# Ordering of the Pool engine's quadrant copies (keep_quadrants) against the Pool instructions around them

A Trainium2 kernel in raw Bass, reviewed for correctness before it was run.

## The reference

~~~python
import numpy as np
import jax
import jax.numpy as jnp
def _softmax(x, axis=-1):
    return jax.nn.softmax(x, axis=axis)
def _gelu(x):
    return jax.nn.gelu(x, approximate=True)
def _silu(x):
    return jax.nn.silu(x)
def _sigmoid(x):
    return jax.nn.sigmoid(x)
def _layernorm(x, axis=-1, eps=1e-5):
    m = jnp.mean(x, axis=axis, keepdims=True)
    v = jnp.var(x, axis=axis, keepdims=True)
    return (x - m) / jnp.sqrt(v + eps)
def _scatter_add(tgt, idx, src, axis=0):
    return tgt.at[idx].add(src)
def _segment_sum(src, seg, n):
    return jax.ops.segment_sum(src, seg, n)
kernel_name = 'mk_conv_seq_d1_conv_nhwc512_d904c1'
def setup_inputs(seed: int = 0):
    np.random.seed(seed)
    _w = jnp.asarray
    def _rec_inputs():
        import jax
        import jax.numpy as jnp
        _gk = jax.random.key(seed)
        x = 7.22e-05 + 1 * jax.random.normal(jax.random.fold_in(_gk, 1), (16, 32, 32, 512), jnp.float32)
        return x
    x = _rec_inputs()
    def _L0_conv_setup():
        import jax, jax.numpy as jnp
        import numpy as np
        N_HEADS = 8
        GROUPS = 32
        EPS = 1e-06
        def _group_norm(x, scale, bias):
            B, T, C = x.shape
            xg = x.reshape(B, T, GROUPS, C // GROUPS)
            mean = xg.mean(axis=(1, 3), keepdims=True)
            var = xg.var(axis=(1, 3), keepdims=True)
            xg = (xg - mean) * jax.lax.rsqrt(var + EPS)
            return xg.reshape(B, T, C) * scale + bias
        def _qkv_attention(qkv):
            bs, length, width = qkv.shape
            ch = width // (3 * N_HEADS)
            q, k, v = jnp.split(qkv, 3, axis=-1)
            scale = 1.0 / np.sqrt(np.sqrt(ch))
            q = (q * scale).reshape(bs * N_HEADS, length, ch)
            k = (k * scale).reshape(bs * N_HEADS, length, ch)
            v = v.reshape(bs * N_HEADS, length, ch)
            weight = jnp.einsum('btc,bsc->bts', q, k)
            weight = jax.nn.softmax(weight.astype(jnp.float32), axis=-1).astype(qkv.dtype)
            a = jnp.einsum('bts,bsc->btc', weight, v)
            return a.reshape(bs, length, -1)
        key = jax.random.key(seed)
        ks = jax.random.split(key, 4)
        B, H, W, C = (16, 32, 32, 512)
        x = jax.random.normal(ks[0], (B, H, W, C), dtype=jnp.float32)
        norm_scale = jnp.ones((C,), dtype=jnp.float32)
        norm_bias = jnp.zeros((C,), dtype=jnp.float32)
        qkv_w = jax.random.normal(ks[1], (C, 3 * C), dtype=jnp.float32) / np.sqrt(C)
        qkv_b = jax.random.normal(ks[2], (3 * C,), dtype=jnp.float32) * 0.02
        proj_w = jax.random.normal(ks[3], (C, C), dtype=jnp.float32) / np.sqrt(C)
        proj_b = jnp.zeros((C,), dtype=jnp.float32)
        return {'x': x, 'norm_scale': norm_scale, 'norm_bias': norm_bias, 'qkv_w': qkv_w, 'qkv_b': qkv_b, 'proj_w': proj_w, 'proj_b': proj_b}
    _L0_conv_all = _L0_conv_setup()
    _L0_conv_in = {k: v for k, v in _L0_conv_all.items() if k in ('norm_scale', 'norm_bias', 'qkv_w', 'qkv_b', 'proj_w', 'proj_b', )}
    del _L0_conv_all
    return {
        "x": x,
        "L0_conv_norm_scale": _L0_conv_in["norm_scale"],
        "L0_conv_norm_bias": _L0_conv_in["norm_bias"],
        "L0_conv_qkv_w": _L0_conv_in["qkv_w"],
        "L0_conv_qkv_b": _L0_conv_in["qkv_b"],
        "L0_conv_proj_w": _L0_conv_in["proj_w"],
        "L0_conv_proj_b": _L0_conv_in["proj_b"],
    }
def reference(x, L0_conv_norm_scale, L0_conv_norm_bias, L0_conv_qkv_w, L0_conv_qkv_b, L0_conv_proj_w, L0_conv_proj_b):
    import jax
    import jax.numpy as jnp
    def _L0_conv_ref(x, norm_scale, norm_bias, qkv_w, qkv_b, proj_w, proj_b):
        import jax, jax.numpy as jnp
        import numpy as np
        N_HEADS = 8
        GROUPS = 32
        EPS = 1e-06
        def _group_norm(x, scale, bias):
            B, T, C = x.shape
            xg = x.reshape(B, T, GROUPS, C // GROUPS)
            mean = xg.mean(axis=(1, 3), keepdims=True)
            var = xg.var(axis=(1, 3), keepdims=True)
            xg = (xg - mean) * jax.lax.rsqrt(var + EPS)
            return xg.reshape(B, T, C) * scale + bias
        def _qkv_attention(qkv):
            bs, length, width = qkv.shape
            ch = width // (3 * N_HEADS)
            q, k, v = jnp.split(qkv, 3, axis=-1)
            scale = 1.0 / np.sqrt(np.sqrt(ch))
            q = (q * scale).reshape(bs * N_HEADS, length, ch)
            k = (k * scale).reshape(bs * N_HEADS, length, ch)
            v = v.reshape(bs * N_HEADS, length, ch)
            weight = jnp.einsum('btc,bsc->bts', q, k)
            weight = jax.nn.softmax(weight.astype(jnp.float32), axis=-1).astype(qkv.dtype)
            a = jnp.einsum('bts,bsc->btc', weight, v)
            return a.reshape(bs, length, -1)
        b = x.shape[0]
        spatial = x.shape[1:-1]
        c = x.shape[-1]
        xf = x.reshape(b, -1, c)
        h = _group_norm(xf, norm_scale, norm_bias)
        qkv = h @ qkv_w + qkv_b
        h = _qkv_attention(qkv)
        h = h @ proj_w + proj_b
        return (xf + h).reshape(b, *spatial, c)
    def _gn(v, G=32, eps=1e-5):
        B_, H_, W_, C_ = v.shape
        g = v.reshape(B_, H_, W_, G, C_ // G)
        m = jnp.mean(g, axis=(1, 2, 4), keepdims=True)
        s = jnp.var(g, axis=(1, 2, 4), keepdims=True)
        return ((g - m) / jnp.sqrt(s + eps)).reshape(v.shape)
    def _ln_c(v, eps=1e-6):
        m = jnp.mean(v, axis=-1, keepdims=True)
        s = jnp.var(v, axis=-1, keepdims=True)
        return (v - m) / jnp.sqrt(s + eps)
    def _ln_t(v, eps=1e-5):
        m = jnp.mean(v, axis=-1, keepdims=True)
        s = jnp.var(v, axis=-1, keepdims=True)
        return (v - m) / jnp.sqrt(s + eps)
    def _to_tokens(v):
        B_, H_, W_, C_ = v.shape
        return v.reshape(B_, H_ * W_, C_)
    def _from_tokens(t, like):
        return t.reshape(like.shape)
    x = _L0_conv_ref(x, L0_conv_norm_scale, L0_conv_norm_bias, L0_conv_qkv_w, L0_conv_qkv_b, L0_conv_proj_w, L0_conv_proj_b)
    return x
_drawn_inputs = setup_inputs
def setup_inputs(seed=0):
    import zlib
    import numpy as np
    out = dict(_drawn_inputs(seed))
    spreads = {'L0_conv_norm_scale': (1.0, 0.6),
     'L0_conv_norm_bias': (0.0, 0.1),
     'L0_conv_proj_b': (0.0, 0.1)}
    factors = {'L0_conv_qkv_b': 8.0}
    for name, (base, spread) in spreads.items():
        noise = np.random.default_rng([zlib.crc32(name.encode()), seed]).standard_normal(out[name].shape)
        drawn = base * np.exp(spread * noise) if base else spread * noise
        out[name] = jnp.asarray(drawn.astype(out[name].dtype))
    for name, factor in factors.items():
        out[name] = (out[name] * factor).astype(out[name].dtype)
    return out
~~~

## The kernel before

This version failed with a data race:

~~~text
RaceCondition: Serialization hazard (Pool instruction with Q7 core 2 reading SBUF partitions 32-47 then Pool instruction with Q7 core 0 reading SBUF partitions 32-47): the earlier instruction is Pool instruction #48 and engine Pool is only synchronized with Pool instructions through #46 when the current instruction issues; two Q7 cores both reading, or both writing, the same 16 SBUF partitions at the same time can corrupt data and hang the Pool engine (seen on trn2 hardware). Make the Pool engine wait for the earlier instruction's completion before it issues the current one.
Earlier instruction:
I-44380 :  PL TensorCopy wait:S[inv_ready]>=1 out=[dt.float32@inv_wide_set:[[256, 128], [1, 256]]] in=[dt.float32@inv_sum_set:[[8, 128], [1, 4], [0, 64]]]  update:S[inv_widened]++1
Current instruction:
I-44383 :  PL TensorCopy out=[dt.float32@probs_t0_set+132096:[[4096, 32], [1, 1024]]] in=[dt.float32@turned0_set+132096:[[4096, 32], [1, 1024]]]  update:S[kept_pool]++1
~~~

~~~python
from contextlib import ExitStack
import concourse.bass as bass
from concourse import mybir
F32 = mybir.dt.float32
F32R = mybir.dt.float32r
ALU = mybir.AluOpType
ACT = mybir.ActivationFunctionType
AX = mybir.AxisListType
P = 128
BATCHES, TOKENS, C = 16, 1024, 512
BLOCKS = TOKENS // P
CH = 64
CHUNKS = C // CH
NPOS = P * CHUNKS
KT = C // P
GROUP = C // 32
EPS = 1e-6
SPB = BLOCKS * CHUNKS
N_SLOTS = BATCHES * SPB
N_BLOCKS = BATCHES * BLOCKS
N_HALVES = 2 * N_BLOCKS
N_PAIRS = N_BLOCKS // 2
PPB = BLOCKS // 2
Q = 32
QUADS = P // Q
HALF = 4
TURN_STEPS = [4, 8, 12, 20, 24, 28, 36, 40]
STAT_STEPS = [8, 12, 20, 24, 28, 36, 40, 42]
AGGREGATE_SLOT = 42
GROUP_MEAN_SLOT = 44
GROUP_VAR_SLOT = 46
LARGE = {0: [("v", 0), ("v", 1)], 4: [("proj", 0), ("qk", 0), ("qk", 1)],
         8: [("qk", 2), ("qk", 3), ("qk", 4), ("qk", 5)], 12: [("qk", 6), ("proj", 1), ("qk", 7)]}
QK_TILES = [0, 1, 4, 5, 2, 3, 6, 7]
START_TILES = [4, 5, 6, 7, 0, 1, 2, 3]
SMALL_BEFORE = 2
MOVE_LAG = 4
KEEP_LAG = 6
SPREAD_LAG = 8
ATTEND_LAG = 10
EVAC_LAG = 12
def within(n, count):
    return 0 <= n < count
def before_start(b):
    return b == -1
def at_least(engine, sem, count):
    if count > 0:
        engine.wait_ge(sem, count)
def group_product(k):
    return {GROUP_MEAN_SLOT: 0, GROUP_VAR_SLOT: 1}.get(k)
def ring_of(i, parity):
    return 1 + parity if i else 0
def both_of(parity):
    return slice(0, 2) if parity == 0 else slice(0, 3, 2)
def attention_block(nc, x, norm_scale, norm_bias, qkv_w, qkv_b, proj_w, proj_b, out):
    x_t = x.rearrange("b h w c -> b (h w) c").rearrange("b (n t) c -> b n t c", t=P)
    out_t = out.rearrange("b h w c -> b (h w) c").rearrange("b (n t) c -> b n t c", t=P)
    with ExitStack() as ctx:
        def sb(name, shape, dt=F32):
            return ctx.enter_context(nc.sbuf_tensor(name, shape, dt))
        def ps(name, shape):
            return ctx.enter_context(nc.psum_tensor(name, shape, F32))
        def sem(name):
            return ctx.enter_context(nc.semaphore(name))
        w_hi = sb("w_hi", [P, KT, 3 * C], F32R)
        w_lo = sb("w_lo", [P, KT, 3 * C], F32R)
        pw_hi = sb("pw_hi", [P, KT, C], F32R)
        pw_lo = sb("pw_lo", [P, KT, C], F32R)
        xt_sb = sb("xt_sb", [P, PPB, KT, 2 * P])
        h_hi = sb("h_hi", [P, KT, 2 * P], F32R)
        h_lo = sb("h_lo", [P, KT, 2 * P], F32R)
        x_res = sb("x_res", [P, C])
        x_next = sb("x_next", [P, C])
        q_hi = [sb(f"qh_{n}", [P, 3, CHUNKS // 2, P], F32R) for n in "eo"]
        q_lo = [sb(f"ql_{n}", [P, 3, CHUNKS // 2, P], F32R) for n in "eo"]
        k_hi = sb("kh", [P, 3, CHUNKS // 2, P], F32R)
        k_lo = sb("kl", [P, 3, CHUNKS // 2, P], F32R)
        v_sb = sb("v", [P, 3, C])
        staged = [sb(f"staged{i}", [P, 2, 2 * P]) for i in range(2)]
        probs = [sb(f"probs{i}", [P, NPOS]) for i in range(2)]
        turned = [sb(f"turned{i}", [P, QUADS, HALF * CHUNKS * Q]) for i in range(2)]
        probs_t = [sb(f"probs_t{i}", [P, QUADS, HALF * CHUNKS * Q]) for i in range(2)]
        attn_hi = sb("attn_hi", [P, 2, 2 * P], F32R)
        attn_lo = sb("attn_lo", [P, 2, 2 * P], F32R)
        attn = sb("attn", [P, 2 * P])
        v_bias = sb("v_bias", [P, C])
        p_bias = sb("p_bias", [P, C])
        ident = sb("ident", [P, P])
        group_avg = sb("group_avg", [P, P])
        qk_bias = sb("qk_bias", [P, 2 * KT])
        n_scale = sb("n_scale", [P, KT])
        n_bias = sb("n_bias", [P, KT])
        bn = sb("bn", [P, KT, BLOCKS, 6])
        mv = sb("mv", [P, KT, 2])
        gmv = sb("gmv", [P, KT, 2])
        dmean = sb("dmean", [P, KT])
        dsq = sb("dsq", [P, KT])
        gvar = sb("gvar", [P, KT])
        rstd = sb("rstd", [P, KT])
        mean_a = sb("mean_a", [P, KT])
        half_neg = sb("half_neg", [P, KT])
        x_mul = sb("x_mul", [P, KT])
        x_add = sb("x_add", [P, KT])
        neg_max = sb("neg_max", [P, 4])
        row_sum = sb("row_sum", [P, 2, HALF])
        inv_sum = sb("inv_sum", [P, 2, HALF])
        inv_wide = sb("inv_wide", [P, HALF * CH])
        w_stage = [probs_t[t // 2][:, :, :].rearrange("p a f -> p (a f)")[:, (t % 2) * 3 * C:(t % 2 + 1) * 3 * C]
                   for t in range(KT)]
        pw_stage = [probs_t[t // 2][:, :, :].rearrange("p a f -> p (a f)")[:, 6 * C + (t % 2) * C:6 * C + (t % 2 + 1) * C]
                    for t in range(KT)]
        x_start = [turned[0][:, n, :] for n in range(PPB)]
        s_ps = [ps(f"s_ps{i}", [P, NPOS]) for i in range(2)]
        c_ps = [ps(f"c_ps{i}", [P, C]) for i in range(2)]
        pv_ps = [ps(f"pv_ps{i}", [P, 2, 2 * P]) for i in range(2)]
        w_loaded = [sem(f"w_loaded{i}") for i in range(3)]
        pw_loaded = sem("pw_loaded")
        const_loaded = sem("const_loaded")
        wide_loaded = sem("wide_loaded")
        const_made = sem("const_made")
        w_rounded = sem("w_rounded")
        w_ready = sem("w_ready")
        bias_scaled = sem("bias_scaled")
        pool_chain = sem("pool_chain")
        x_loaded = sem("x_loaded")
        stored = sem("stored")
        x_start_loaded = [sem(f"x_start_loaded{i}") for i in range(PPB)]
        xs_loaded = sem("xs_loaded")
        xt_turned = sem("xt_turned")
        bn_done = sem("bn_done")
        aggregated = sem("aggregated")
        mean_off = sem("mean_off")
        group_full = sem("group_full")
        group_taken = sem("group_taken")
        affine_ready = sem("affine_ready")
        xt_normed = sem("xt_normed")
        h_rounded = sem("h_rounded")
        h_split = sem("h_split")
        affine_step = sem("affine_step")
        residual_ready = sem("residual_ready")
        qk_full = sem("qk_full")
        qk_staged = sem("qk_staged")
        qk_rounded = sem("qk_rounded")
        qk_ready = sem("qk_ready")
        v_full = sem("v_full")
        v_ready = sem("v_ready")
        scores_full = sem("scores_full")
        max_ready = sem("max_ready")
        probs_ready = sem("probs_ready")
        probs_turned = sem("probs_turned")
        kept_act = sem("kept_act")
        kept_pool = sem("kept_pool")
        moved = [[sem(f"moved{i}{n}") for n in range(QUADS)] for i in range(2)]
        inv_ready = sem("inv_ready")
        inv_widened = sem("inv_widened")
        inv_full = sem("inv_full")
        inv_taken = sem("inv_taken")
        pv_done = sem("pv_done")
        attn_scaled = sem("attn_scaled")
        attn_rounded = sem("attn_rounded")
        attn_ready = sem("attn_ready")
        proj_full = sem("proj_full")
        out_ready = sem("out_ready")
        def attended_pair(b, k):
            return PPB * b + k // 16
        def made_pair(b, k):
            return PPB * b + k // 16 + 1
        def qk_tile(b, n):
            return START_TILES[n] if before_start(b) else QK_TILES[n]
        def proj_block(b, k, n):
            return BLOCKS * b + 2 * (k // 16) - 2 + n
        def xt_pair(b, k):
            return PPB * b + k // 16 + 2
        def half_at(b, k, lag):
            return 2 * BLOCKS * b + (k - lag) // HALF
        units = [(k, i) for k in range(0, SPB, HALF) for i in range(len(LARGE[k % 16]))]
        small_ps = s_ps[0][:, 0:C]
        def bank(k, i):
            return c_ps[units.index((k, i)) % 2]
        def emptied(b, k, i):
            kind, n = LARGE[k % 16][i]
            if kind == "proj":
                h = proj_block(b, k, n)
                return within(h, N_BLOCKS), out_ready, h + 1
            if kind == "qk":
                g = made_pair(b, k)
                return within(g, N_PAIRS), qk_staged, 2 * KT * g + n + 1
            g = attended_pair(b, k)
            return within(g, N_PAIRS), v_ready, 2 * g + n + 1
        def await_bank(pe, b, k, i):
            at = units.index((k, i))
            for back in range(2, 2 * len(units) + 1, 2):
                bb = b + (at - back) // len(units)
                if bb < -1:
                    return
                exists, taken, count = emptied(bb, *units[(at - back) % len(units)])
                if exists:
                    pe.wait_ge(taken, count)
                    return
        def group_product_taken(b, k):
            return group_taken, 2 * (b + 1) + group_product(k) + 1
        def batches(slot):
            for b in range(-1, BATCHES):
                for k in range(SPB):
                    slot(b, k)
            for k in range(16):
                slot(BATCHES, k)
        def in_steps(step):
            return lambda b, k: step(b, k) if k % 2 == 0 else None
        def load_x_start(queue, n):
            for z in range(QUADS):
                tiles = x_t[0, 2 * n:2 * n + 2, :, P * z:P * (z + 1)].rearrange("n (a i) c -> i (n a) c", i=Q)
                queue.dma_start(x_start[n][Q * z:Q * (z + 1), :].rearrange("p (m c) -> p m c", c=P), tiles
                                ).then_inc(x_start_loaded[n], 16)
        block = ctx.enter_context(nc.Block())
        @block.sync
        def _(sp):
            def load_weight_rows(sp, part, t):
                cols = slice(part * C, (part + 1) * C)
                for z in range(QUADS):
                    rows = qkv_w[P * z + Q * t:P * z + Q * (t + 1), cols]
                    sp.dma_start(w_stage[t][Q * z:Q * (z + 1), cols], rows).then_inc(w_loaded[part], 16)
            for n in range(2):
                load_x_start(sp, n)
            for part in (1, 0, 2):
                for t in range(KT):
                    load_weight_rows(sp, part, t)
            for t in range(KT):
                sp.dma_start(pw_stage[t], proj_w[t * P:(t + 1) * P, :]).then_inc(pw_loaded, 16)
            def load_x_tile(b, u):
                if within(b, BATCHES - 1):
                    at_least(sp, xt_turned, BLOCKS * (b + 1) + u)
                    for z in range(QUADS):
                        part = x_t[b + 1, u, :, P * z:P * (z + 1)].rearrange("(a i) c -> i a c", i=Q)
                        sp.dma_start(x_next[Q * z:Q * (z + 1), :].rearrange("p (a c) -> p a c", a=QUADS), part
                                     ).then_inc(xs_loaded, 16)
            def load_residual(b, n):
                h = BLOCKS * b + n
                if within(h, N_BLOCKS):
                    at_least(sp, stored, 16 * h)
                    sp.dma_start(x_res[:, :], x_t[b + n // BLOCKS, n % BLOCKS]).then_inc(x_loaded, 16)
            def move_half(b, k):
                n = (k - MOVE_LAG) // HALF
                half = 2 * BLOCKS * b + n
                if not within(half, N_HALVES):
                    return
                at_least(sp, probs_turned, HALF * half + HALF)
                at_least(sp, pv_done, half - 1)
                for step in range(1, QUADS):
                    for a in range(QUADS):
                        to = (a + step) % QUADS
                        sp.dma_start(probs_t[n % 2][Q * to:Q * (to + 1), a, :],
                                     turned[n % 2][Q * a:Q * (a + 1), to, :]).then_inc(moved[n % 2][to], 16)
            def slot(b, k):
                if k % HALF == MOVE_LAG % HALF:
                    move_half(b, k)
                if k % 16 == 1:
                    load_residual(b, 2 * (k // 16) - 2)
                if k % 16 == 9:
                    load_residual(b, 2 * (k // 16) - 1)
                if k == 1:
                    load_x_tile(b, 0)
                if k - 2 in TURN_STEPS[:-1]:
                    load_x_tile(b, TURN_STEPS.index(k - 2) + 1)
            batches(slot)
            sp.wait_ge(stored, 16 * N_BLOCKS)
        @block.tensor
        def _(pe):
            def scores(b, k):
                s = SPB * b + k
                g, i, c, parity = PPB * b + k // 16, (k // 8) % 2, k % 8, (k // 16) % 2
                at = ring_of(i, parity)
                if g == 0 and i == 0:
                    pe.wait_ge(qk_ready, START_TILES.index(c // 2) + 1)
                elif k % 16 == 0:
                    pe.wait_ge(qk_ready, 2 * KT * (g + 1))
                if within(s - 2, N_SLOTS):
                    pe.wait_ge(probs_ready, s - 1)
                if group_product(k - 2) is not None and within(b + 1, BATCHES):
                    pe.wait_ge(*group_product_taken(b, k - 2))
                for n, (q, keys) in enumerate(((q_hi, k_hi), (q_hi, k_lo), (q_lo, k_hi))):
                    for par, rows in enumerate((slice(0, CH), slice(CH, P))):
                        last = nc.tensor.matmul(s_ps[k % 2][:, par * C:(par + 1) * C], q[c % 2][rows, at, c // 2, :],
                                                keys[rows, at, :, :].rearrange("p j t -> p (j t)"),
                                                start=(n == 0), stop=(n == 2))
                last.then_inc(scores_full, 1)
            def spread_inverse(b, k):
                n = (k - SPREAD_LAG) // HALF
                half, side = 2 * BLOCKS * b + n, n % 2
                pe.wait_ge(inv_widened, half + 1)
                at_least(pe, attn_scaled, half - 1)
                for u in range(2):
                    last = nc.tensor.transpose(pv_ps[side][:, 1, u * P:(u + 1) * P], inv_wide[:, u * P:(u + 1) * P],
                                               ident[:, :])
                last.then_inc(inv_full, 1)
            def attend(b, k):
                n = (k - ATTEND_LAG) // HALF
                half, side = 2 * BLOCKS * b + n, n % 2
                i, parity = (n // 2) % 2, (n // 4) % 2
                for quad in range(QUADS):
                    pe.wait_ge(moved[n % 2][quad], 48 * (BLOCKS * b + n // 2 + 1))
                pe.wait_ge(kept_act, 2 * (half + 1))
                pe.wait_ge(kept_pool, 2 * (half + 1))
                if n % 4 == 0:
                    pe.wait_ge(v_ready, 2 * (PPB * b + n // 4) + 1)
                if n % 4 == 2:
                    pe.wait_ge(v_ready, 2 * (PPB * b + n // 4) + 2)
                for kt in range(8):
                    chunk = 2 * (kt % 4) + kt // 4
                    for par in range(2):
                        p_t = probs_t[n % 2][:, :, :].rearrange("p a (u r k i) -> p r k u a i", u=2, r=2, k=CHUNKS)
                        last = nc.tensor.matmul(
                            pv_ps[side][CH * par:CH * (par + 1), 0, :],
                            v_sb[:, ring_of(i, parity), CH * chunk:CH * (chunk + 1)],
                            p_t[:, par, kt, :, :, :],
                            start=(kt == 0), stop=(kt == 7))
                last.then_inc(pv_done, 1)
            def project(b, k, i, n):
                h, c = proj_block(b, k, n), bank(k, i)
                if not within(h, N_BLOCKS):
                    return
                if h == 0:
                    pe.wait_ge(w_ready, 3 + KT)
                pe.wait_ge(attn_ready, 2 * h + 2)
                await_bank(pe, b, k, i)
                for j in range(KT):
                    a_hi = attn_hi[:, j // 2, (j % 2) * P:(j % 2 + 1) * P]
                    a_lo = attn_lo[:, j // 2, (j % 2) * P:(j % 2 + 1) * P]
                    nc.tensor.matmul(c[:, :], a_hi, pw_hi[:, j, :], start=(j == 0), stop=False)
                    nc.tensor.matmul(c[:, :], a_hi, pw_lo[:, j, :], start=False, stop=False)
                    last = nc.tensor.matmul(c[:, :], a_lo, pw_hi[:, j, :], start=False, stop=(j == KT - 1))
                last.then_inc(proj_full, 1)
            def make_qk(b, k, i, n):
                g, c, tile = made_pair(b, k), bank(k, i), qk_tile(b, n)
                if not within(g, N_PAIRS):
                    return
                if before_start(b) and n == 0:
                    pe.wait_ge(w_ready, 1)
                if before_start(b) and n == KT:
                    pe.wait_ge(w_ready, 2)
                await_bank(pe, b, k, i)
                for t in range(KT):
                    if n == 0 and t % 2 == 0:
                        pe.wait_ge(h_split, 2 * g + t // 2 + 1)
                    wh, wl = (w[:, t, tile * P:(tile + 1) * P] for w in (w_hi, w_lo))
                    nc.tensor.matmul(c[:, 0:2 * P], wh, h_hi[:, t, :], start=(t == 0), stop=False)
                    nc.tensor.matmul(c[:, 0:2 * P], wh, h_lo[:, t, :], start=False, stop=False)
                    last = nc.tensor.matmul(c[:, 0:2 * P], wl, h_hi[:, t, :], start=False, stop=(t == KT - 1))
                last.then_inc(qk_full, 1)
            def make_v(b, k, i, n):
                if not within(attended_pair(b, k), N_PAIRS):
                    return
                c = bank(k, i)
                if attended_pair(b, k) == 0 and n == 0:
                    pe.wait_ge(w_ready, 3)
                await_bank(pe, b, k, i)
                for t in range(KT):
                    hh, hl = (h[:, t, n * P:(n + 1) * P] for h in (h_hi, h_lo))
                    nc.tensor.matmul(c[:, :], hh, w_hi[:, t, 2 * C:3 * C], start=(t == 0), stop=False)
                    nc.tensor.matmul(c[:, :], hh, w_lo[:, t, 2 * C:3 * C], start=False, stop=False)
                    last = nc.tensor.matmul(c[:, :], hl, w_hi[:, t, 2 * C:3 * C], start=False, stop=(t == KT - 1))
                last.then_inc(v_full, 1)
            def average_groups(b, k):
                n = group_product(k)
                if n is None or not within(b + 1, BATCHES):
                    return
                if not before_start(b):
                    pe.wait_ge(probs_ready, SPB * b + k + 1)
                pe.wait_ge(aggregated, 2 * (b + 1) + n + 1)
                src = mv[:, :, :].rearrange("p t s -> p (t s)") if n == 0 else dsq[:, :]
                nc.tensor.matmul(small_ps[:, 0:(2 - n) * KT], group_avg[:, :], src,
                                 start=True, stop=True).then_inc(group_full, 1)
            make = {"v": make_v, "qk": make_qk, "proj": project}
            def step(b, k):
                s = SPB * b + k
                if within(s, N_SLOTS):
                    scores(b, k)
                    scores(b, k + 1)
                if k % HALF == 0:
                    if within(s - SPREAD_LAG, N_SLOTS):
                        spread_inverse(b, k)
                    for i, (kind, n) in enumerate(LARGE[k % 16]):
                        if i == SMALL_BEFORE:
                            average_groups(b, k)
                        make[kind](b, k, i, n)
                else:
                    if within(s - ATTEND_LAG, N_SLOTS):
                        attend(b, k)
                    average_groups(b, k)
            pe.wait_ge(const_made, 2)
            batches(in_steps(step))
        @block.scalar
        def _(act):
            def softmax_exp(b, k):
                s = SPB * b + k
                act.wait_ge(max_ready, s + 1)
                nc.scalar.activation(probs[k % 2][:, :], s_ps[k % 2][:, :], ACT.Exp,
                                     bias=neg_max[:, k % 4:k % 4 + 1],
                                     accum_out=row_sum[:, (k // HALF) % 2, k % HALF:k % HALF + 1]
                                     ).then_inc(probs_ready, 1)
            def stage_qk(b, k, i):
                n = LARGE[k % 16][i][1]
                g, c, tile = made_pair(b, k), bank(k, i), qk_tile(b, n)
                if not within(g, N_PAIRS):
                    return
                act.wait_ge(qk_full, 2 * KT * g + n + 1)
                if before_start(b) and n == 0:
                    act.wait_ge(bias_scaled, 1)
                at_least(act, qk_ready, 2 * KT * g + n - 1)
                if tile >= KT:
                    nc.scalar.activation(staged[n % 2][:, 0, :], c[:, 0:2 * P], ACT.Identity,
                                         bias=qk_bias[:, tile:tile + 1]).then_inc(qk_staged, 1)
                    return
                for par, of in enumerate((slice(0, CH), slice(CH, P))):
                    for to in (slice(0, CH), slice(CH, P)):
                        last = nc.scalar.activation(staged[n % 2][to, par, :], c[of, 0:2 * P], ACT.Identity,
                                                    bias=qk_bias[of, tile:tile + 1])
                last.then_inc(qk_staged, 1)
            def store(b, n):
                h = BLOCKS * b + n
                if within(h, N_BLOCKS):
                    act.wait_ge(out_ready, h + 1)
                    act.dma_start(out_t[h // BLOCKS, h % BLOCKS], x_res[:, :]).then_inc(stored, 16)
            def keep_quadrants(b, k):
                n = (k - KEEP_LAG) // HALF
                half = 2 * BLOCKS * b + n
                act.wait_ge(probs_turned, HALF * half + HALF)
                at_least(act, pv_done, half - 1)
                for a in (2, 3):
                    quad = slice(Q * a, Q * (a + 1))
                    nc.scalar.copy(probs_t[n % 2][quad, a, :], turned[n % 2][quad, a, :]).then_inc(kept_act, 1)
            def norm_x(b, k, n):
                if k == 3 * 16:
                    act.wait_ge(affine_ready, b + 2)
                for ct in (2 * n, 2 * n + 1):
                    x_ct = xt_sb[:, (k // 16 + 1) % PPB, ct, :]
                    last = nc.scalar.activation(x_ct, x_ct, ACT.Identity,
                                                bias=x_add[:, ct:ct + 1], scale=x_mul[:, ct:ct + 1])
                last.then_inc(xt_normed, 1)
            def take_inverse(b, k):
                n = (k - EVAC_LAG) // HALF
                half, side = 2 * BLOCKS * b + n, n % 2
                act.wait_ge(pv_done, half + 1)
                at_least(act, attn_ready, half)
                nc.scalar.copy(attn[:, :], pv_ps[side][:, 1, :]).then_inc(inv_taken, 1)
            def round_qkv_weights(part):
                act.wait_ge(w_loaded[part], 16 * KT * QUADS)
                cols = slice(part * C, (part + 1) * C)
                for t in range(KT):
                    nc.scalar.activation(w_hi[:, t, cols], w_stage[t][:, cols], ACT.Identity,
                                         scale=CH ** -0.5 if part == 1 else 1.0).then_inc(w_rounded, 1)
            def round_proj_weights():
                act.wait_ge(pw_loaded, 16 * KT)
                for t in range(KT):
                    nc.scalar.copy(pw_hi[:, t, :], pw_stage[t]).then_inc(w_rounded, 1)
            def step(b, k):
                s = SPB * b + k
                if k % HALF == EVAC_LAG % HALF and within(s - EVAC_LAG, N_SLOTS):
                    take_inverse(b, k)
                if within(s, N_SLOTS):
                    softmax_exp(b, k)
                if k % 16 == 8:
                    stage_qk(b, k, 0)
                if within(s, N_SLOTS):
                    softmax_exp(b, k + 1)
                if k % 16 == 12:
                    stage_qk(b, k, 0)
                if k % 16 == 4:
                    stage_qk(b, k, 1)
                if k % 16 == 4 or k % 16 == 12:
                    stage_qk(b, k, 2)
                if k % 16 == 8:
                    stage_qk(b, k, 1)
                    stage_qk(b, k, 2)
                    stage_qk(b, k, 3)
                if k % HALF == KEEP_LAG % HALF and within(s - KEEP_LAG, N_SLOTS):
                    keep_quadrants(b, k)
                if k % 16 == 6:
                    store(b, 2 * (k // 16) - 2)
                if k % 16 == 14:
                    store(b, 2 * (k // 16) - 1)
                if k % 16 == 0 and within(made_pair(b, k), N_PAIRS):
                    norm_x(b, k, 0)
                    norm_x(b, k, 1)
                if before_start(b) and k == GROUP_VAR_SLOT:
                    round_qkv_weights(1)
                    round_qkv_weights(0)
                if before_start(b) and k == GROUP_VAR_SLOT + 4:
                    round_qkv_weights(2)
                if b == 0 and k == 0:
                    round_proj_weights()
            for n in range(2, PPB):
                load_x_start(act, n)
            with nc.allow_non_contiguous_dma("vectors to the partitions, once"):
                for vector, row in ((n_scale, norm_scale), (n_bias, norm_bias)):
                    for z in range(QUADS):
                        act.dma_start(vector[Q * z:Q * (z + 1), :], row[P * z:P * (z + 1)].rearrange("(t j) -> j t", j=Q)
                                      ).then_inc(const_loaded, 16)
                act.dma_start(qk_bias[:, :], qkv_b[0:2 * C].rearrange("(j p) -> p j", p=P)).then_inc(const_loaded, 16)
            for bias, row in ((v_bias, qkv_b[2 * C:3 * C]), (p_bias, proj_b)):
                act.dma_start(bias[:, :], row.rearrange("(a n) -> a n", a=1).broadcast_to([P, C])).then_inc(wide_loaded, 16)
            batches(in_steps(step))
        @block.vector
        def _(dve):
            def split_qkv_weights(part):
                cols, scale = slice(part * C, (part + 1) * C), CH ** -0.5 if part == 1 else 1.0
                for t in range(KT):
                    dve.wait_ge(w_rounded, KT * (1, 0, 2)[part] + t + 1)
                    last = nc.vector.scalar_tensor_tensor(w_lo[:, t, cols], w_stage[t][:, cols], scale,
                                                          w_hi[:, t, cols].bitcast(F32), ALU.mult, ALU.subtract)
                last.then_inc(w_ready, 1)
            def split_proj_weights():
                for t in range(KT):
                    dve.wait_ge(w_rounded, 3 * KT + t + 1)
                    nc.vector.tensor_tensor(pw_lo[:, t, :], pw_stage[t], pw_hi[:, t, :].bitcast(F32),
                                            ALU.subtract).then_inc(w_ready, 1)
            def scale_bias():
                dve.wait_ge(const_loaded, 16 * 9)
                nc.vector.tensor_scalar(qk_bias[:, KT:2 * KT], qk_bias[:, KT:2 * KT], CH ** -0.5, None,
                                        ALU.mult).then_inc(bias_scaled, 1)
            def turn_x(b, u):
                if before_start(b):
                    dve.wait_ge(x_start_loaded[u // 2], 16 * QUADS)
                    tile = x_start[u // 2][:, u % 2 * C:(u % 2 + 1) * C]
                else:
                    dve.wait_ge(xs_loaded, 16 * QUADS * (BLOCKS * b + u + 1))
                    tile = x_next[:, :]
                if u % 2 == 0:
                    at_least(dve, h_split, 2 * (PPB * b + u // 2 + 1))
                dst = xt_sb[:, u // 2, :, u % 2 * P:(u % 2 + 1) * P].rearrange("p k (a i) -> p k a i", i=Q)
                nc.vector.transpose(dst, tile.rearrange("p (a k j) -> p k a j", a=QUADS, k=KT)).then_inc(xt_turned, 1)
            def turn(b, k):
                t = SPB * b + k
                n, i = k // HALF, k % HALF
                half = 2 * BLOCKS * b + n
                dve.wait_ge(probs_ready, t + 1)
                if i == 0 and within(half - 2, N_HALVES):
                    for quad in range(QUADS):
                        dve.wait_ge(moved[n % 2][quad], 48 * (BLOCKS * b + n // 2))
                    dve.wait_ge(kept_act, 2 * (half - 1))
                    dve.wait_ge(kept_pool, 2 * (half - 1))
                dst = turned[n % 2][:, :, :].rearrange("p b (s k i) -> p s k b i", s=HALF, k=CHUNKS)[:, i, :, :, :]
                nc.vector.transpose(dst, probs[k % 2][:, :].rearrange("p (k b j) -> p k b j", k=CHUNKS, b=QUADS)
                                    ).then_inc(probs_turned, 1)
            def invert(b, k):
                n = k // HALF
                half = 2 * BLOCKS * b + n
                at_least(dve, inv_widened, half - 1)
                nc.vector.reciprocal(inv_sum[:, n % 2, :], row_sum[:, n % 2, :]).then_inc(inv_ready, 1)
            def scale_attn(b, k):
                n = (k - EVAC_LAG) // HALF
                half, side = 2 * BLOCKS * b + n, n % 2
                dve.wait_ge(inv_taken, half + 1)
                nc.vector.tensor_tensor(attn[:, :], pv_ps[side][:, 0, :], attn[:, :], ALU.mult).then_inc(attn_scaled, 1)
            def largest(b, k):
                dve.wait_ge(scores_full, SPB * b + k + 1)
                nc.vector.tensor_reduce(neg_max[:, k % 4:k % 4 + 1], s_ps[k % 2][:, :], AX.X, ALU.max,
                                        negate=True).then_inc(max_ready, 1)
            def take_v(b, k, i):
                n, g, parity = LARGE[k % 16][i][1], attended_pair(b, k), (k // 16) % 2
                if not within(g, N_PAIRS):
                    return
                dve.wait_ge(v_full, 2 * g + n + 1)
                if g == 0 and n == 0:
                    dve.wait_ge(wide_loaded, 16 * 2)
                if n == 0 and within(g - 1, N_PAIRS):
                    dve.wait_ge(pv_done, 4 * (g - 1) + 2)
                if n == 1 and within(g - 2, N_PAIRS):
                    dve.wait_ge(pv_done, 4 * (g - 1))
                nc.vector.tensor_tensor(v_sb[:, ring_of(n, parity), :], bank(k, i)[:, :], v_bias[:, :],
                                        ALU.add).then_inc(v_ready, 1)
            def take_proj(b, k, i):
                h = proj_block(b, k, LARGE[k % 16][i][1])
                if not within(h, N_BLOCKS):
                    return
                dve.wait_ge(proj_full, h + 1)
                dve.wait_ge(residual_ready, h + 1)
                nc.vector.tensor_tensor(x_res[:, :], bank(k, i)[:, :], x_res[:, :], ALU.add).then_inc(out_ready, 1)
            def step(b, k):
                s = SPB * b + k
                if within(s, N_SLOTS):
                    largest(b, k)
                    largest(b, k + 1)
                if k % HALF == EVAC_LAG % HALF and within(s - EVAC_LAG, N_SLOTS):
                    scale_attn(b, k)
                if within(s, N_SLOTS):
                    turn(b, k)
                if k % 16 == 0:
                    take_v(b, k, 0)
                if k % 16 == 4:
                    take_proj(b, k, 0)
                if b == 0 and k == 2:
                    split_proj_weights()
                if within(s, N_SLOTS):
                    turn(b, k + 1)
                if k % 16 == 0:
                    take_v(b, k, 1)
                if k % 16 == 12:
                    take_proj(b, k, 1)
                if k % HALF == HALF - 2 and within(s, N_SLOTS):
                    invert(b, k)
                statistics(b, k)
                if before_start(b) and k == GROUP_VAR_SLOT:
                    scale_bias()
                    split_qkv_weights(1)
                    split_qkv_weights(0)
                if before_start(b) and k == GROUP_VAR_SLOT + 4:
                    split_qkv_weights(2)
            def statistics(b, k):
                if not within(b + 1, BATCHES):
                    return
                nb = b + 1
                if k in TURN_STEPS:
                    turn_x(b, TURN_STEPS.index(k))
                if k in STAT_STEPS:
                    u = STAT_STEPS.index(k)
                    dve.wait_ge(xt_turned, BLOCKS * nb + u + 1)
                    if u == 0:
                        at_least(dve, aggregated, 2 * nb)
                    for t in range(KT):
                        last = nc.vector.bn_stats(bn[:, t, u, :], xt_sb[:, u // 2, t, u % 2 * P:(u % 2 + 1) * P])
                    last.then_inc(bn_done, 1)
                if k == AGGREGATE_SLOT:
                    at_least(dve, bn_done, BLOCKS * (nb + 1))
                    for t in range(KT):
                        last = nc.vector.bn_aggr(mv[:, t, :], bn[:, t, :, :].rearrange("p u s -> p (u s)"))
                    last.then_inc(aggregated, 1)
                if k == GROUP_MEAN_SLOT:
                    dve.wait_ge(group_full, 2 * nb + 1)
                    at_least(dve, affine_ready, nb)
                    nc.vector.tensor_copy(gmv[:, :, :].rearrange("p t s -> p (t s)"), small_ps[:, 0:2 * KT]).then_inc(group_taken, 1)
                    dve.wait_ge(group_taken, 2 * nb + 1)
                    nc.vector.tensor_tensor(dmean[:, :], mv[:, :, 0], gmv[:, :, 0], ALU.subtract).then_inc(mean_off, 1)
                    dve.wait_ge(mean_off, nb + 1)
                    nc.vector.tensor_tensor(dsq[:, :], dmean[:, :], dmean[:, :], ALU.mult).then_inc(aggregated, 1)
                if k == GROUP_VAR_SLOT:
                    dve.wait_ge(group_full, 2 * nb + 2)
                    nc.vector.scalar_tensor_tensor(gvar[:, :], small_ps[:, 0:KT], EPS, gmv[:, :, 1],
                                                   ALU.add, ALU.add).then_inc(group_taken, 1)
            batches(in_steps(step))
        @block.gpsimd
        def _(pool):
            nc.gpsimd.memset(ident[:, :], 0.0).then_inc(pool_chain, 1)
            nc.gpsimd.memset(group_avg[:, :], 1.0 / GROUP).then_inc(pool_chain, 1)
            nc.gpsimd.memset(half_neg[:, :], -0.5).then_inc(pool_chain, 1)
            pool.wait_ge(pool_chain, 3)
            nc.gpsimd.affine_select(out=ident[:, :], in_=ident[:, :], compare_op=ALU.not_equal, fill=1.0, base=0,
                                    pattern=[[-1, P]], channel_multiplier=1).then_inc(const_made, 1)
            groups = group_avg[:, :].rearrange("p (g c) -> p g c", c=GROUP)
            nc.gpsimd.affine_select(out=groups, in_=groups, compare_op=ALU.is_ge, fill=0.0, base=0,
                                    pattern=[[-GROUP, P // GROUP], [0, GROUP]], channel_multiplier=1).then_inc(pool_chain, 1)
            pool.wait_ge(pool_chain, 4)
            nc.gpsimd.affine_select(out=groups, in_=groups, compare_op=ALU.is_ge, fill=0.0, base=GROUP - 1,
                                    pattern=[[GROUP, P // GROUP], [0, GROUP]], channel_multiplier=-1).then_inc(const_made, 1)
            pool.wait_ge(const_loaded, 16 * 9)
            def split_h(b, k):
                g = made_pair(b, k)
                at_least(pool, v_full, 2 * g)
                for n in range(2):
                    part = slice(2 * n, 2 * n + 2)
                    h = xt_sb[:, (k // 16 + 1) % PPB, part, :]
                    at_least(pool, xt_normed, 2 * g + n + 1)
                    nc.gpsimd.tensor_copy(h_hi[:, part, :], h).then_inc(h_rounded, 1)
                    pool.wait_ge(h_rounded, 2 * g + n + 1)
                    nc.gpsimd.tensor_tensor(h_lo[:, part, :], h, h_hi[:, part, :].bitcast(F32),
                                            ALU.subtract).then_inc(h_split, 1)
            def split_qk(b, k, n):
                g, both, tile = made_pair(b, k), both_of((k // 16 + 1) % 2), qk_tile(b, n)
                j = tile % KT
                if not within(g, N_PAIRS):
                    return
                done = 2 * KT * g + n
                def src(par):
                    return staged[n % 2][:, par, :].rearrange("p (i t) -> p i t", i=2)
                at_least(pool, qk_staged, done + 1)
                if tile < KT:
                    for par in range(2):
                        last = nc.gpsimd.tensor_copy(q_hi[par][:, both, j, :], src(par))
                else:
                    last = nc.gpsimd.tensor_copy(k_hi[:, both, j, :], src(0))
                last.then_inc(qk_rounded, 1)
                at_least(pool, qk_rounded, done + 1)
                if tile < KT:
                    for par in range(2):
                        last = nc.gpsimd.tensor_tensor(q_lo[par][:, both, j, :], src(par),
                                                       q_hi[par][:, both, j, :].bitcast(F32), ALU.subtract)
                else:
                    last = nc.gpsimd.tensor_tensor(k_lo[:, both, j, :], src(0),
                                                   k_hi[:, both, j, :].bitcast(F32), ALU.subtract)
                last.then_inc(qk_ready, 1)
            def split_attn(b, n):
                half, side = 2 * BLOCKS * b + n, n % 2
                if not within(half, N_HALVES):
                    return
                at_least(pool, attn_scaled, half + 1)
                at_least(pool, proj_full, BLOCKS * b + n // 2)
                nc.gpsimd.tensor_copy(attn_hi[:, side, :], attn[:, :]).then_inc(attn_rounded, 1)
                pool.wait_ge(attn_rounded, half + 1)
                nc.gpsimd.tensor_tensor(attn_lo[:, side, :], attn[:, :], attn_hi[:, side, :].bitcast(F32),
                                        ALU.subtract).then_inc(attn_ready, 1)
            def widen_inverse(b, k):
                n = k // HALF
                half = 2 * BLOCKS * b + n
                if not within(half, N_HALVES):
                    return
                at_least(pool, inv_ready, half + 1)
                at_least(pool, inv_full, half)
                sums = inv_sum[:, n % 2, :].rearrange("p (s a) -> p s a", a=1).broadcast_to([P, HALF, CH])
                nc.gpsimd.tensor_copy(inv_wide[:, :].rearrange("p (s c) -> p s c", s=HALF), sums).then_inc(inv_widened, 1)
            def add_bias(b, n):
                h = BLOCKS * b + n
                if not within(h, N_BLOCKS):
                    return
                at_least(pool, x_loaded, 16 * (h + 1))
                if h == 0:
                    pool.wait_ge(wide_loaded, 16 * 2)
                nc.gpsimd.tensor_tensor(x_res[:, :], x_res[:, :], p_bias[:, :], ALU.add).then_inc(residual_ready, 1)
            def affine(b):
                nb = b + 1
                pool.wait_ge(group_taken, 2 * nb + 2)
                nc.gpsimd.tensor_tensor(rstd[:, :], gvar[:, :], half_neg[:, :], ALU.pow).then_inc(affine_step, 1)
                at_least(pool, xt_normed, 2 * PPB * nb)
                pool.wait_ge(affine_step, 3 * nb + 1)
                nc.gpsimd.tensor_tensor(x_mul[:, :], rstd[:, :], n_scale[:, :], ALU.mult).then_inc(affine_step, 1)
                pool.wait_ge(affine_step, 3 * nb + 2)
                nc.gpsimd.tensor_tensor(mean_a[:, :], gmv[:, :, 0], x_mul[:, :], ALU.mult).then_inc(affine_step, 1)
                pool.wait_ge(affine_step, 3 * nb + 3)
                nc.gpsimd.tensor_tensor(x_add[:, :], n_bias[:, :], mean_a[:, :], ALU.subtract).then_inc(affine_ready, 1)
            def keep_quadrants(b, k):
                n = k // HALF - 1
                half = 2 * BLOCKS * b + n
                if not within(half, N_HALVES):
                    return
                pool.wait_ge(probs_turned, HALF * half + HALF)
                at_least(pool, pv_done, half - 1)
                for a in (0, 1):
                    quad = slice(Q * a, Q * (a + 1))
                    nc.gpsimd.tensor_copy(probs_t[n % 2][quad, a, :], turned[n % 2][quad, a, :]).then_inc(kept_pool, 1)
            def four_slots(b, k):
                m, pair = k % 16, k // 16
                keep_quadrants(b, k)
                if m == 4:
                    add_bias(b, 2 * pair - 2)
                if m == 12:
                    add_bias(b, 2 * pair - 1)
                if m == 12:
                    split_qk(b, k, LARGE[m][0][1])
                if m == 8:
                    split_qk(b, k, LARGE[m][0][1])
                    split_qk(b, k, LARGE[m][1][1])
                split_attn(b, (k - EVAC_LAG) // HALF)
                if m == 0 and within(made_pair(b, k), N_PAIRS):
                    split_h(b, k)
                if m == 4:
                    split_qk(b, k, LARGE[m][1][1])
                if m == 4 or m == 12:
                    split_qk(b, k, LARGE[m][2][1])
                if m == 8:
                    split_qk(b, k, LARGE[m][2][1])
                    split_qk(b, k, LARGE[m][3][1])
                widen_inverse(b, k)
                if k == GROUP_MEAN_SLOT and within(b + 1, BATCHES):
                    affine(b)
            batches(lambda b, k: four_slots(b, k) if k % HALF == 0 else None)
_INS = ["x", "L0_conv_norm_scale", "L0_conv_norm_bias", "L0_conv_qkv_w", "L0_conv_qkv_b", "L0_conv_proj_w",
        "L0_conv_proj_b"]
def kernel(**inputs):
    import numpy as np
    import concourse.bacc as bacc
    from concourse.bass_utils import run_bass_kernel_spmd
    nc = bacc.Bacc("TRN2", target_bir_lowering=False, num_devices=1, dynamic_dma_scratch_size=1024)
    arrays, args = {}, []
    for name in _INS:
        a = np.ascontiguousarray(inputs[name])
        arrays[f"in_{name}"] = a
        args.append(nc.dram_tensor(f"in_{name}", a.shape, F32, kind="ExternalInput").ap())
    result = nc.dram_tensor("result", arrays["in_x"].shape, F32, kind="ExternalOutput").ap()
    attention_block(nc, *args, result)
    run = run_bass_kernel_spmd(nc, [arrays], core_ids=[0])
    return run.results[0]["result"]
~~~

## The change

Two of the four diagonal quadrants of each turned probability tile are copied on Pool as 32-partition instructions, while every other Pool instruction spans 128 partitions. A copy that starts at partition 32 is served by different Q7 cores than a full-width instruction uses for those partitions, so neighbouring Pool instructions must not overlap it. The change makes Pool wait for its preceding instruction before the copies, orders the two copies, and waits for both before going on. The batch step in which the group-norm affine follows the widening of the inverse sums gets its own wait.

~~~diff
--- before.py
+++ after.py
@@ -732,11 +732,16 @@
                 if not within(half, N_HALVES):
                     return
                 pool.wait_ge(probs_turned, HALF * half + HALF)
                 at_least(pool, pv_done, half - 1)
+                pool.wait_ge(inv_widened, half + 1)
+                if k == GROUP_MEAN_SLOT + HALF:
+                    at_least(pool, affine_ready, min(b + 2, BATCHES))
                 for a in (0, 1):
                     quad = slice(Q * a, Q * (a + 1))
+                    at_least(pool, kept_pool, 2 * half + a)
                     nc.gpsimd.tensor_copy(probs_t[n % 2][quad, a, :], turned[n % 2][quad, a, :]).then_inc(kept_pool, 1)
+                pool.wait_ge(kept_pool, 2 * half + 2)
             def four_slots(b, k):
                 m, pair = k % 16, k // 16
                 keep_quadrants(b, k)
                 if m == 4:
~~~

## The check

The check is the build for the chip, then a run in the instruction-level simulator with its race detector on. The run must end, and the outputs must be finite and agree with the reference within bounds. The ways it can end:

A. it passes
B. a data race: two accesses to the same memory (SBUF, PSUM or DRAM) that nothing orders, a PSUM bank conflict among them
C. a semaphore race: a wait that different increments can meet, or an increment or clear that is not ordered with a wait and can change what the wait sees
D. deadlock or hang: instructions wait on each other for ever, whether the build finds the cycle, the simulator stops, or the run times out
E. NaN or inf turns up in an output or on the way
F. wrong values: finite, but they differ from the reference by more than the check allows
G. a read of memory that was never written or still holds another tile's data, or an access out of bounds
H. the build refuses the kernel: no space, an operand or instruction that the hardware rules do not allow, or a check of the builder such as low-precision accumulation
I. the chip stops the program with an error

## The review, before the run

**The reported hazard.** The copy with `a = 1` reads partitions 32-63 through cores 0 and 1. The full-width `widen_inverse` before it reads partitions 32-47 through core 2. The fix must cover the last Pool instruction before the copies, in every trip, and everything after them.

**Entry side.** `keep_quadrants(b, k)` opens `four_slots`, so its predecessor is the tail of the previous call.
- That tail is `widen_inverse(b, k-4)`, with n = (k-4)//4, the same n as `k // HALF - 1`. It raises `inv_widened` to exactly half+1, the value waited for.
- At k = 0, n = -1 and half = 16b-1. The previous call was (b-1, 60) with half 16(b-1)+15, the same number.
- At b = 16, k = 0 the half is 255, and the wait for 256 is met by (15, 60).
- Only `affine(b)` can follow the widening, at k = 44. Its last instruction brings `affine_ready` to b+2, and the k = 48 copy waits for `min(b + 2, BATCHES)`. At b = 15 no affine runs, the total is 16, and the minimum is 16.
- The tool message speaks of being synchronised "through #46". The skill's GPSIMD Engine Reference says an instruction completes only when all eight cores have, and each core takes instructions in order. Waiting on the last one therefore covers earlier ones such as `split_h`.

**Exit side.** `pool.wait_ge(kept_pool, 2 * half + 2)` holds `add_bias`, `split_qk`, `split_attn` and `split_h`. Between the copies the wait is 2·half+1, exactly the first copy's increment. No other Pool instruction starts off partition 0.

**Deadlock.** Every new wait is on a Pool instruction already issued, so it adds no cross-engine edge. The longer loops:
- `widen_inverse(n)` needs `inv_full` from `spread_inverse(n-1)`, at PE step 4n+4. That needs the widening of n-1 and scores reaching back to slot 4n+3.
- At PE step 16p, past the first pair, `scores` needs eight `qk_ready`. Pool's split of tile 7 precedes the `widen_inverse` that waits on that PE step.
- Pool step 44 holds in `affine` for DVE step 46. That needs PE's `attend(9)`, whose copies were made at Pool step 40.
- DVE `turn` at i = 0 needs `kept_pool` 2(half-1), produced at Pool step 4n-4.

No cycle found.

**Buffers.**
- `turned`: DVE waits for `moved` 48·(8b+n//2), `kept_act` and `kept_pool` before rewriting. Safe.
- `probs_t`: SP, ACT and Pool all wait for `pv_done` half-1, so the attend two halves back is finished. PE waits for all four `moved` and both kept counts. The weight staging here is dead by then: DVE's `split_proj_weights` precedes `turn(0, 3)`.
- `inv_sum`, `inv_wide`, `attn`, `attn_hi` and `attn_lo`: guarded by `inv_widened`, `inv_full`, `attn_ready` and `proj_full`. Counts match for negative n too.
- q and k rings: slot 0 is refilled tile by tile only after the matching scores, because `make_qk` follows them on PE; v slot 0 waits for `pv_done`. Slots 1 and 2 alternate by pair. Safe.
- `x_res`: load, bias, projection and store form a chain through `stored`.

**PSUM.** Eight banks are used. `small_ps` shares `s_ps[0]`: PE waits for `probs_ready` before writing it, and `scores` at k = 46 and 48 waits for `group_taken`. `pv_ps[side]` is reused only after `attn_scaled` half-1.

**Semaphore races.** `kept_pool`, `inv_widened` and `affine_ready` have one in-order producer. DMA semaphores are not refilled before their waiters pass.

**Values.** The diagonal block `turned[quad a, a]` goes to `probs_t[quad a, a]`, the blocks SP's `step in range(1, QUADS)` skips. Key order (chunk = 2(kt%4)+kt//4) and the attention layout agree with the projection. The change touches no arithmetic, shape or allocation.

**Least trust.** The k = 48 special case deserves least trust, since it alone breaks the "widening is last" pattern; it holds for b = 0 to 15. The earlier run stopped at the first copies, so the steady state rests on reading alone.

Chances: A 0.83, B 0.07, C 0.01, D 0.03, E 0.01, F 0.03, G 0.01, H 0.005, I 0.005.

Forecast: A

## The result

The version passed the check. It also gave the right result on a Trainium2 chip.

## Why

**What went wrong before.** The earlier run decides which hazard the change had to remove. The message names two Pool instructions: a full-width copy that reads partitions 32-47 through Q7 core 2, and a 32-partition copy that reads partitions 32-47 through Q7 core 0. The second operand, `turned0_set+132096:[[4096, 32], [1, 1024]]`, starts at 32·4096 + 1024, which is partition 32, quadrant 1. This is the `a = 1` copy in `keep_quadrants`.

The first instruction waits for `S[inv_ready]>=1`, so it is the widening of half 0, at b = 0, k = 0. `split_h` comes just before it in code order. Its last wait, on `h_rounded`, follows its second `h_hi` copy, and one subtraction stands between that copy and the widening. This agrees with "only synchronized with Pool instructions through #46" and a widening at #48.

**Entry.** `pool.wait_ge(inv_widened, half + 1)` now stands before both copies. `four_slots` calls `keep_quadrants` first and `widen_inverse` near its end, so the widening of the same half ends the previous call, except where `affine` follows it. It raises `inv_widened` to exactly half + 1.

Had the wait been `half`, the count reached before this widening would have met it (0 for the reported half), so it would not have covered the widening (not run). The subtraction at #47 has no wait of its own. The Trainium skill, page "GPSIMD Engine Reference", says an instruction completes when all eight cores are done and each core goes on in order. Waiting for #48 therefore covers #47, and the detector accepted it.

**After the affine.** `affine(b)` follows the widening only at k = 44, so the wait on `inv_widened` does not cover it, and the copies at k = 48 have another wait: `at_least(pool, affine_ready, min(b + 2, BATCHES))`. For b = 0 to 14, `affine(b)` brings the count to b + 2. At b = 15 no affine runs and the total stays 16. Without `min` the wait would ask for 17 and Pool would stop for ever. Without the whole wait, only the wait between the two copies would stand between the full-width `x_add` subtraction on core 2 and the `a = 1` copy, which uses core 0 on the same partitions. Both variants are not run.

**Exit.** `pool.wait_ge(kept_pool, 2 * half + 2)` holds back `add_bias`, `split_qk`, `split_attn`, `split_h` and the next widening, all full-width. Each half adds two increments, so the count is met by this trip's second copy. One less would let a full-width instruction start on core 2 beside the second copy. One more would wait for a copy that stands later in Pool's own stream, a hang. Both are not run.

**No new cycle.** Each added wait is on an increment of a Pool instruction that stands earlier in Pool's own program. Pool can only be delayed by it. The data path is unchanged: the same blocks go to the same places.

**What the evidence does not settle.** The wait between the two copies, `at_least(pool, kept_pool, 2 * half + a)`, may not be needed. By the mapping in the message, a 32-partition copy starting at 32 puts core 0 on partitions 32-47, so the two copies would be done by the same cores on different partitions. The earlier run left it out, but it stopped at the race between the second copy and the widening, so it does not settle this; no run leaves out that wait alone. The earlier run stopped at its first race, so it does not show that the affine wait or the exit wait was needed. For the exit wait the counts say so, no run does. The cost in time is not shown.

## On a chip

The detector judges whether waits order the two cores, not how far the eight cores really drift apart, so a simulator pass leaves real timing open; here the version also gave the right result on a chip. This rests on the Trainium skill's "GPSIMD Engine Reference", which says consecutive Pool instructions are not a barrier between cores, and on the tool message, which says such overlap can corrupt data and hang the engine on trn2 hardware.

## The review in hindsight

The forecast was right. The deciding step was taking the reported pair as one case of a rule: "The fix must cover the last Pool instruction before the copies, in every trip, and everything after them." The review then found that last instruction for ordinary trips, for the batch boundary at k = 0, for the final trip at b = 16, and for k = 48 with the `min` at b = 15.

The second step that mattered was "Every new wait is on a Pool instruction already issued, so it adds no cross-engine edge", which closes the deadlock question for the added lines. The review also explained why waiting for the widening covers the `split_h` subtraction, which the message left unsynchronised.

It did not ask whether the wait between the two copies was needed. By the core mapping in the message it may not be, but that has no bearing on the result.

## What to carry to other kernels

When a Pool instruction starts off partition 0, its cores can serve other partitions than they do in a full-width instruction, so order it by waits on completion, not by program order, against the Pool instruction before it and the one after it. Find the true predecessor in every trip, including the trip in which an extra instruction runs and the first and last trips. Check that the count of each such wait is reached by an increment earlier in the same engine's program, including in the trip where the extra instruction is skipped.
